# A change to a kernel

A Trainium2 kernel in raw Bass. Each change is traced through the code before it is run; then its result is given, and at the end why.

## The inputs

From the reference program:

~~~python
kernel_name = 'mk_early_fusion_d1_tok_img256_r4_36b31c'
~~~

The reference program's inputs, by name, type and shape:

~~~text
x: float32 [64, 64, 64, 64]
txt: float32 [64, 128, 64]
L0_tok_ln_q_w: float32 [64]
L0_tok_ln_q_b: float32 [64]
L0_tok_Wq: float32 [64, 64]
L0_tok_ln_kv_w: float32 [64]
L0_tok_ln_kv_b: float32 [64]
L0_tok_Wkv: float32 [128, 64]
L0_tok_proj_w: float32 [64, 64]
L0_tok_proj_b: float32 [64]
L0_attn_gamma: float32 [64]
L0_attn_beta: float32 [64]
L0_attn_Wq: float32 [64, 256]
L0_attn_Wk: float32 [64, 256]
L0_attn_Wv: float32 [64, 256]
L0_attn_Wg: float32 [64, 256]
L0_attn_bg: float32 [256]
L0_attn_Wo: float32 [256, 64]
L0_attn_bo: float32 [64]
L0_ffn_route_id: int32 [64]
L0_ffn_Wi: float32 [128, 64]
L0_ffn_bi: float32 [128]
L0_ffn_Wr: float32 [2, 16, 128, 128]
L0_ffn_br: float32 [2, 16, 128]
L0_ffn_Ws: float32 [2, 1, 128, 128]
L0_ffn_bs: float32 [2, 1, 128]
L0_ffn_Wo: float32 [64, 128]
L0_ffn_bo: float32 [64]
~~~

## The kernel

This version passes the check below. Parts that the changes do not touch are left out, as marked.

~~~python
from contextlib import ExitStack
import numpy as np
import concourse.bass as bass
from concourse import mybir
ALU = mybir.AluOpType
ACT = mybir.ActivationFunctionType
AX = mybir.AxisListType.X
F32 = mybir.dt.float32
F16 = mybir.dt.float16
I32 = mybir.dt.int32
NEWTON = 3
ROOT_FACTOR = 0.375
PAIRS, RING = 32, 4
P = 128
# ... lines 15 to 19 left out
def spread(ap, axis, count):
    ap = ap.unsqueeze(axis)
    shape = list(ap.shape)
    shape[axis] = count
    return ap.to_broadcast(shape)
# ... lines 25 to 31 left out
class Memory:
    def __init__(self, nc, stack, prefix=""):
        self.nc, self.stack, self.prefix = nc, stack, prefix
    def sb(self, name, shape, dtype=F32):
        return self.stack.enter_context(self.nc.sbuf_tensor(self.prefix + name, shape, dtype))
    def ps(self, name, shape, dtype=F32):
        return self.stack.enter_context(self.nc.psum_tensor(self.prefix + name, shape, dtype))
    def sem(self, name):
        return self.stack.enter_context(self.nc.semaphore(self.prefix + name))
# ... lines 41 to 43 left out
class SetupWeights:
    LOADS, SPLITS, OTHERS = 11, 8, 5
    FIRST, ALL = 13, 21
    def __init__(self, x, w, k, t, scratch, banks):
        C = 64
        self.x, self.w, self.k, self.bank = x, w, k, banks
# ... lines 50 to 66 left out
        self.vec, self.product, self.weights_moved = t.sem("vec"), t.sem("product"), t.sem("weights_moved")
# ... lines 68 to 94 left out
    def constants(self, pool):
# ... lines 96 to 103 left out
        pool.tensor_copy(self.k.ident16[:], self.k.ident[:]).then_inc(self.made, 1)
    def stepper(self, dve):
        def step(instruction):
            self.steps += 1
            instruction.then_inc(self.vec, 1)
            dve.wait_ge(self.vec, self.steps)
# ... lines 110 to 128 left out
    def prepare_split(self, dve):
# ... lines 130 to 132 left out
        split = [(self.k.w_qk[:, 0].rearrange("p (g a h c) -> p a g h c", g=4, a=2, h=2)[:, n],
# ... lines 134 to 142 left out
    def halves(self, dve, n, dst, src_of, scale=1.0):
        dve.wait_ge(self.product, n + 1)
        dve.tensor_scalar(dst[0:64, 0:64], src_of(0), scale, None, ALU.mult)
        dve.tensor_scalar(dst[64:128, 64:128], src_of(1), scale, None, ALU.mult).then_inc(self.weights_moved, 1)
# ... lines 147 to 154 left out
    def move_part(self, dve, n):
        step = self.stepper(dve)
        def copy(dst, src, scale=1.0):
            dve.wait_ge(self.product, n + 1)
            dve.tensor_scalar(dst, src, scale, None, ALU.mult).then_inc(self.weights_moved, 1)
        bank = self.bank[n % 2]
# ... lines 161 to 183 left out
    def turn_first(self, pe):
        pe.wait_ge(self.made, 2)
        pe.wait_ge(self.vec, self.FIRST)
        pe.transpose(self.next_bank(pe)[:, 0:128], self.wkv2[:].rearrange("p a b -> p (a b)"), self.k.ident[:]).then_inc(self.product, 1)
        pe.transpose(self.next_bank(pe)[:, 0:64], self.wq2[:].rearrange("p a b -> p (a b)"),
                     self.k.ident[0:64, 0:64]).then_inc(self.product, 1)
    def turn_part(self, pe, n):
        bank = self.next_bank(pe)
# ... lines 192 to 202 left out
        else:
            pe.wait_ge(self.vec, self.ALL)
            last = pe.transpose(bank[:, 0:32], self.brs[:], self.k.ident[0:32, 0:32])
        last.then_inc(self.product, 1)
def local_attention(nc, x, w, text_store, zT, k):
    ROOTING = 10
    with ExitStack() as stack:
# ... lines 210 to 224 left out
        top = t.sb("top", [P, 16])
        weight = t.sb("weight", [P, 256])
        inv = [t.sb(f"inv{i}", [P, 16]) for i in range(2)]
# ... lines 228 to 235 left out
        logit, var, half_sq, denom = l_bank[:, 0:256], l_bank[:, 256:324], l_bank[:, 324:392], l_bank[:, 392:408]
# ... lines 237 to 249 left out
        top_ready, shifted, exp_ready = t.sem("top_ready"), t.sem("shifted"), t.sem("exp_ready")
        weight_ready, denom_ready, inv_ready = t.sem("weight_ready"), t.sem("denom_ready"), t.sem("inv_ready")
        v_mm, wv_done, agg_part, agg_ready = t.sem("v_mm"), t.sem("wv_done"), t.sem("agg_part"), t.sem("agg_ready")
# ... lines 253 to 289 left out
        with nc.Block() as block:
# ... lines 291 to 320 left out
            def _(pool):
# ... lines 322 to 343 left out
                def normalise(u, half):
# ... lines 345 to 347 left out
                    pool.tensor_tensor(agg_n[:].rearrange("p (g d) -> p g d", d=8),
                                       agg[:].rearrange("p (g d) -> p g d", d=8),
                                       spread(inv[half][:], 2, 8), ALU.mult).then_inc(agg_n_ready, 1)
                def weigh_text(r):
# ... lines 352 to 354 left out
                    pool.tensor_tensor(part, part, spread(k.gamma_row[:], 1, 2), ALU.mult).then_inc(text_weighted, 1)
                    pool.wait_ge(text_weighted, r + 1)
                    pool.tensor_tensor(part, part, spread(k.beta_row[:], 1, 2), ALU.add).then_inc(text_done, 1)
                def second_text_part(m):
                    pool.wait_ge(text_hi, m + 1)
                    pool.tensor_tensor(text_split[m][:, :, 1, :], k.h_tok[:, 16 * m:16 * m + 16, 2, :], text_split[m][:, :, 0, :],
                                       ALU.subtract).then_inc(text_split_ready, 1)
# ... lines 362 to 380 left out
            def _(act):
                load_half(act, x, k, 0, 0, 0)
                load_half(act, x, k, 0, 0, 1)
                def reorder(r, slot, half, i):
                    s2 = slot % 2
                    act.wait_ge(x_loaded[s2][half], 16 * (r // 2) + 16)
                    if i == 0:
                        wait(act, v_mm, 8 * (r - RING) + 4 * half + 4)
# ... lines 389 to 393 left out
                def square_pixels(r, slot, half, img, part):
# ... lines 395 to 397 left out
                    bank = square_banks(r, half, part)[img]
# ... lines 399 to 410 left out
                def affine_means(r):
# ... lines 412 to 414 left out
                    act.activation(q_hatT[:], q_bank[:, 0:256], ACT.Identity, bias=k.lnq_b[:, 0:1],
                                   scale=k.lnq_w[:, 0:1]).then_inc(q_hatT_ready, 1)
                def move_queries(r, slot):
                    wait(act, kq_done, 8 * (r - 2) + 8)
                    act.wait_ge(q_mm, r + 1)
                    act.activation(q[slot % 2][:].rearrange("p a b -> p (a b)"), q_bank[:, 256:512], ACT.Copy).then_inc(q_ready, 1)
                def exponential(u):
                    act.wait_ge(shifted, u + 1)
                    act.activation(logit, logit, ACT.Exp).then_inc(exp_ready, 1)
                def turned(u):
                    act.wait_ge(agg_turned, u + 1)
                    wait(act, proj_mm, u)
                    act.activation(aggT[:], token_bank(u)[:, 0:P], ACT.Copy).then_inc(aggT_ready, 1)
                def first_text_part(m):
                    act.wait_ge(text_done, 8 * m + 8)
                    act.wait_ge(feat_done, 2 * PAIRS)
                    act.wait_ge(v_mm, 4 * (2 * PAIRS - 4))
                    act.activation(text_split[m][:, :, 0, :], k.h_tok[:, 16 * m:16 * m + 16, 2, :], ACT.Copy).then_inc(text_hi, 1)
                def move_text(m, a):
                    act.wait_ge(text_turned, 2 * m + a + 1)
                    act.wait_ge(v_mm, 4 * (2 * PAIRS - 6))
                    act.wait_ge(feat_done, 2 * PAIRS)
                    act.activation(zT[:, 16 * m + 8 * a:16 * m + 8 * a + 8, 2 * P:3 * P], text_bank, ACT.Copy).then_inc(text_moved, 1)
                def normalise_text(b):
                    act.wait_ge(text_ready, 1)
                    act.activation(k.h_tok[:, b, 2, :], k.h_tok[:, b, 2, :], ACT.Identity, bias=text_shift[:, b:b + 1],
                                   scale=text_rstd[:, b:b + 1]).then_inc(text_normed, 1)
# ... lines 442 to 510 left out
            def _(pe):
# ... lines 512 to 533 left out
                def prepare_b(r):
                    pe.wait_ge(q_hat_ready, r + 1)
                    for half in range(2):
                        last = pe.transpose(q_bank[:, P * half:P * half + P], q_hat[:, P * half:P * half + P], k.ident[:])
# ... lines 538 to 550 left out
                def values(u, slot, half, i):
                    if u < LATE or 4 * (u - LATE) + i < 3:
                        wait(pe, wv_done, min(4 * u + i, 4 * LATE))
                        if u >= LATE and i > 0:
                            pe.wait_ge(summed_squares[i - 1], 4 * PAIRS)
                    else:
                        pe.wait_ge(wv_done, 4 * u + i - 2)
                    bank = value_bank(u, i)
                    for j in range(4):
                        last = pe.matmul(bank[:, j, :], patches(slot, half, i, j), k.w_v[:],
                                         start=True, stop=True)
                    last.then_inc(v_mm, 1)
# ... lines 563 to 569 left out
                def turn(u):
# ... lines 571 to 573 left out
                    pe.transpose(token_bank(u)[:, 0:P], agg_n[:], k.ident[:]).then_inc(agg_turned, 1)
                def project(u, slot, half):
                    pe.wait_ge(aggT_ready, u + 1)
                    bank = token_bank(u)
                    pe.matmul(bank[:, P:2 * P], aggT[:], k.w_proj[:], start=True, stop=False)
                    pe.matmul(bank[:, P:2 * P], feat_ch[slot][:, half, :], k.mean_ident[:], start=False, stop=True).then_inc(proj_mm, 1)
                def sum_last(half, i):
                    pe.wait_ge(wv_done, 4 * LAST + i + 1)
                    pe.wait_ge(kq_done, 4 * LAST + 4)
                    for n in range(4 * i, 4 * i + 4):
                        last = pe.matmul(last_sum, k.ident[:], wv[half][:, n], start=(n == 0), stop=(n == 15))
                    if i == 3:
                        last.then_inc(last_summed, 1)
                def body(r, slot, halves=(0, 1)):
                    for half in halves:
# ... lines 589 to 596 left out
                        if unit_in(u - 1):
                            values(u - 1, prev, other, 0)
# ... lines 599 to 602 left out
                        if unit_in(u - 1):
                            values(u - 1, prev, other, 1)
                        if unit_in(u):
                            keys(u, slot, half, 3)
                        if unit_in(u - 1):
                            values(u - 1, prev, other, 2)
# ... lines 609 to 618 left out
                        if unit_in(u - 1):
                            values(u - 1, prev, other, 3)
# ... lines 621 to 628 left out
                def empty(slot):
                    values(LAST, at(slot, -1), 1, 0)
                    turn_text(2, 0)
                    values(LAST, at(slot, -1), 1, 1)
                    values(LAST, at(slot, -1), 1, 2)
                    turn_text(2, 1)
                    values(LAST, at(slot, -1), 1, 3)
# ... lines 636 to 645 left out
                pe.wait_ge(setup.vec, 3)
# ... lines 647 to 674 left out
            def _(dve):
# ... lines 676 to 706 left out
                def normalise_means(r, slot):
                    view = "p (g c) -> p g c"
                    dve.wait_ge(rstd_ready, r + 1)
                    dve.scalar_tensor_tensor(out=q_hat[:].rearrange(view, g=4), in0=q_bank[:, 256:512].rearrange(view, g=4),
                                             scalar=ROOT_FACTOR / 16, in1=spread(rstd[slot % 2][:, 32:34].rearrange("p g m -> p (g m)"), 2, 64),
                                             op0=ALU.mult, op1=ALU.mult).then_inc(q_hat_ready, 1)
                def score(u, r, slot, half, i):
                    dve.wait_ge(k_mm, 4 * u + i + 1)
                    dve.wait_ge(q_ready, r + 1)
                    dve.tensor_tensor(kq[:, 4 * i:4 * i + 4, :], k_bank[i % 2][:],
                                      spread(q[slot % 2][:, half, :], 1, 4), ALU.mult).then_inc(kq_done, 1)
                def sum_scores(u, part):
# ... lines 719 to 721 left out
                    dve.tensor_reduce(logit[:, P * part:P * part + P],
                                      kq[:, 8 * part:8 * part + 8].rearrange("p n (h d) -> p (n h) d", d=8), AX, ALU.add).then_inc(logits_raw, 1)
                def scale_logits(u, slot, half):
                    dve.wait_ge(logits_raw, 2 * u + 2)
                    rs = rstd[slot % 2][:, 16 * half:16 * half + 16].rearrange("p g m -> p (g m)")
                    dve.tensor_tensor(logit.rearrange("p (a h) -> p a h", h=8), logit.rearrange("p (a h) -> p a h", h=8),
                                      spread(rs, 2, 8), ALU.mult).then_inc(logits_ready, 1)
                def find_top(u):
                    dve.wait_ge(logits_ready, u + 1)
                    dve.tensor_reduce(top[:], logit.rearrange("p (n g) -> p g n", g=16), AX, ALU.max).then_inc(top_ready, 1)
                def shift(u):
                    dve.wait_ge(top_ready, u + 1)
                    dve.tensor_tensor(logit.rearrange("p (n g) -> p n g", g=16), logit.rearrange("p (n g) -> p n g", g=16),
                                      spread(top[:], 1, 16), ALU.subtract).then_inc(shifted, 1)
                def weights(u, slot, half):
                    dve.wait_ge(exp_ready, u + 1)
                    wait(dve, wv_done, 4 * u)
                    rs = rstd[slot % 2][:, 16 * half:16 * half + 16].rearrange("p g m -> p (g m)")
                    dve.tensor_tensor(weight[:].rearrange("p (a h) -> p a h", h=8), logit.rearrange("p (a h) -> p a h", h=8),
                                      spread(rs, 2, 8), ALU.mult).then_inc(weight_ready, 1)
                def denominators(u):
                    dve.wait_ge(exp_ready, u + 1)
                    dve.tensor_reduce(denom, logit.rearrange("p (n g) -> p g n", g=16), AX, ALU.add).then_inc(denom_ready, 1)
                def invert(u, half):
                    dve.wait_ge(denom_ready, u + 1)
                    wait(dve, agg_n_ready, u - 1)
                    dve.reciprocal(inv[half][:], denom).then_inc(inv_ready, 1)
                def weigh(u, half, i):
                    dve.wait_ge(v_mm, 4 * u + i + 1)
                    dve.wait_ge(weight_ready, u + 1)
                    wait(dve, agg_ready, u - 1)
                    dve.tensor_tensor(wv[half][:, 4 * i:4 * i + 4, :].rearrange("p n (h d) -> p (n h) d", d=8),
                                      value_bank(u, i)[:].rearrange("p n (h d) -> p (n h) d", d=8),
                                      spread(weight[:, 64 * i:64 * i + 64], 2, 8), ALU.mult).then_inc(wv_done, 1)
# ... lines 756 to 788 left out
                def divide_last(half):
# ... lines 790 to 792 left out
                    dve.tensor_tensor(agg_n[:].rearrange("p (g d) -> p g d", d=8), last_sum.rearrange("p (g d) -> p g d", d=8),
                                      spread(inv[half][:], 2, 8), ALU.mult).then_inc(agg_n_ready, 1)
                def body(r, slot, halves=(0, 1)):
                    for half in halves:
# ... lines 797 to 807 left out
                        if now:
                            score(u, r, slot, half, 0)
# ... lines 810 to 818 left out
                        if now:
                            score(u, r, slot, half, 1)
# ... lines 821 to 826 left out
                        if now:
                            score(u, r, slot, half, 2)
# ... lines 829 to 848 left out
                        if now:
                            score(u, r, slot, half, 3)
# ... lines 851 to 865 left out
                score(0, 0, 0, 0, 0)
                for r in range(18, 25):
                    measure_text(r)
                score(0, 0, 0, 0, 1)
                for r in range(25, PAIRS):
                    measure_text(r)
                score(0, 0, 0, 0, 2)
                sum_scores(0, 0)
                score(0, 0, 0, 0, 3)
                text_roots()
                body(0, 0, (1,))
                over_pairs(body, 1)
def tied_scores(nc, zT, h_half, h_stores, h_source, k):
    GROUPS, CHUNKS, TEXT = 16, 12, 4
# ... lines 880 to 894 stand in the diff
        projected, moved_a, moved_v, summed = t.sem("projected"), t.sem("moved_a"), t.sem("moved_v"), t.sem("summed")
        vec, exp_ready, att_turned, att_used = t.sem("vec"), t.sem("exp_ready"), t.sem("att_turned"), t.sem("att_used")
        h_loaded = t.sem("h_loaded")
        PARTS = (2, 0, 1)
        UNITS = [(g, j) for j in PARTS for g in range(4)]
        TURNS, LATE = {2: (4,), 3: (5, 6), 5: (8,), 6: (9,), 7: (10,)}, {4: 7, 8: 11}
        def place(m):
            return PARTS[m // 4], GROUPS * (m % 4)
        def per_token(tile, m):
            j, b = place(m)
            return tile[:].rearrange("p (j b) -> p j b", j=2)[:, j, b:b + GROUPS].unsqueeze(2).to_broadcast([P, GROUPS, 64])
        def move(eng, u, a, done, op):
            eng.wait_ge(projected, 16 * u + a + 1)
            wait(eng, summed, u - 1)
            for kind in range(2):
                last = op(qk[u % 2][:, kind, :, :, 4 * a:4 * a + 4],
                          bank[a % 4][:, :, kind].rearrange("p s h c -> p c h s"))
            last.then_inc(done, 1)
        with nc.Block() as block:
            @block.sync
            def _(sp):
# ... lines 916 to 918 left out
                sp.wait_ge(centred, CHUNKS - TEXT)
# ... lines 920 to 922 left out
            def _(pool):
                for n in range(CHUNKS - TEXT):
                    z = normed[(n + TEXT) % 3]
                    pool.wait_ge(scaled, n + 1)
                    pool.tensor_tensor(z[:], z[:], spread(k.gamma_row[:], 1, GROUPS), ALU.mult).then_inc(weighted, 1)
                    pool.wait_ge(weighted, n + 1)
                    pool.tensor_tensor(z[:], z[:], spread(k.beta_row[:], 1, GROUPS), ALU.add).then_inc(norm_ready, 1)
            @block.tensor
            def _(pe):
                def turn(m):
                    pe.wait_ge(split_ready, m - TEXT + 1)
                    for a in range(2):
                        wait(pe, z_moved, 2 * (m - TEXT - 1) + a + 1)
                        for i in range(8):
                            last = pe.transpose(turn_bank[a][:, i, :], split[m % 2][:, 8 * a + i].rearrange("p s c -> p (s c)"), k.ident16[:])
                        last.then_inc(turned, 1)
                def project(u, part_of):
                    g, j = UNITS[u]
                    for s in range(16 * part_of, 16 * part_of + 16):
                        a = s // 4
                        if s % 16 == 0:
                            wait(pe, z_moved, 2 * (4 * PARTS.index(j) + part_of - TEXT) + 2)
# ... lines 945 to 947 left out
                        for part in range(2):
                            last = pe.matmul(bank[a % 4][:, s % 4].rearrange("p k h c -> p (k h c)"),
                                             zT[:, s, P * j:P * j + P], k.w_qk[:, part, P * g:P * g + P],
# ... lines 951 to 953 left out
                def score_sums(u, first, count):
# ... lines 955 to 958 left out
                    for c in range(first, first + count):
                        for h in range(2):
                            last = pe.matmul(s_bank[64 * h:64 * h + 64, g], q[:, 0, c, h], q[:, 1, c, h],
# ... lines 962 to 964 left out
                pe.matmul(s_bank[:].rearrange("p g t -> p (g t)"), k.ident[0:1, :], k.ident[0:1, 1:2].to_broadcast([1, 256]),
# ... lines 966 to 968 left out
                for u in range(1, len(UNITS)):
                    for n in range(4):
                        if n == 3 and u in LATE:
                            turn(LATE[u])
                        project(u, n)
                    score_sums(u - 1, 0, 16)
                    for m in TURNS.get(u, ()):
# ... lines 976 to 984 stand in the diff
                    wait(act, norm_ready, m - TEXT + 1)
                    wait(act, turned, 2 * (m - TEXT - 1))
                    act.activation(split[m % 2][:, :, 0, :], normed[m % 3][:], ACT.Copy).then_inc(hi_ready, 1)
                def move_turned(m):
                    j, b = place(m)
                    for a in range(2):
                        act.wait_ge(turned, 2 * (m - TEXT) + a + 1)
                        act.activation(zT[:, b + 8 * a:b + 8 * a + 8, P * j:P * j + P], turn_bank[a][:], ACT.Copy).then_inc(z_moved, 1)
                def moves(u, columns):
                    for a in columns:
                        move(act, u, a, moved_a, lambda o, i: act.activation(o, i, ACT.Copy, scale=1.0 / 64))
                moves(0, range(0, 16, 2))
                for u in range(1, len(UNITS)):
# ... lines 998 to 1003 left out
                    else:
                        turns = TURNS.get(u, ())
                        moves(u, (0, 2, 4, 6))
                        for m in turns[:1]:
                            first_part(m)
                        moves(u, (8, 10, 12, 14))
                        for m in turns[1:]:
# ... lines 1011 to 1018 stand in the diff
                def step(instruction):
                    instruction.then_inc(rooting, 1)
                    count[0] += 1
                    dve.wait_ge(rooting, count[0])
                def centre(m):
                    j, b = place(m)
                    if m >= TEXT + 3:
                        dve.wait_ge(split_ready, m - TEXT - 2)
                    dve.tensor_tensor(normed[m % 3][:], k.h_tok[:, b:b + GROUPS, j, :], per_token(mean, m), ALU.subtract).then_inc(centred, 1)
                def scale(m):
                    z = normed[m % 3]
                    dve.wait_ge(centred, m - TEXT + 1)
                    dve.tensor_tensor(z[:], z[:], per_token(rstd, m), ALU.mult).then_inc(scaled, 1)
                def second_part(m):
                    dve.wait_ge(hi_ready, m - TEXT + 1)
                    dve.tensor_tensor(split[m % 2][:, :, 1, :], normed[m % 3][:], split[m % 2][:, :, 0, :],
                                      ALU.subtract).then_inc(split_ready, 1)
# ... lines 1036 to 1051 left out
                def normalise(m):
                    centre(m)
                    scale(m)
# ... lines 1055 to 1065 left out
                scale(4)
                for u in range(2, len(UNITS)):
                    if u == 2:
# ... lines 1069 to 1075 left out
                        scale(6)
                    elif u == 3:
# ... lines 1078 to 1080 left out
                        scale(7)
# ... lines 1082 to 1084 left out
                    elif u == 4:
# ... lines 1086 to 1090 left out
                        scale(8)
                        moves(u, (13, 15))
                    elif u < 8:
# ... lines 1094 to 1096 left out
                        second_part(u + 3)
                        moves(u, (9, 11))
                        scale(u + 4)
                        moves(u, (13, 15))
                    elif u == 8:
                        moves(u, (1, 3))
                        second_part(11)
                        moves(u, range(5, 16, 2))
# ... lines 1105 to 1138 stand in the diff
        rstd = [t.sb(f"ffn_rstd{i}", [P, 2 * CH]) for i in range(2)]
        normed = [t.sb(f"ffn_normed{i}", [P, CH, 64]) for i in range(4)]
        split = [t.sb(f"ffn_split{i}", [P, CH, 2, 64], F16) for i in range(4)]
        v_bank = t.ps("value_bank", [P, 2, 256])
        g_bank = t.ps("gate_bank", [P, 64, CH])
# ... lines 1144 to 1151 stand in the diff
        hi_ready, split_ready, z_turned, z_moved = t.sem("hi_ready"), t.sem("split_ready"), t.sem("z_turned"), t.sem("z_moved")
        h_stored, joined, bias_joined = t.sem("h_stored"), t.sem("joined"), t.sem("bias_joined")
        late_centred, late_split, late_moved = t.sem("late_centred"), t.sem("late_split"), t.sem("late_moved")
        expert_turned, expert_moved = t.sem("expert_turned"), t.sem("expert_moved")
        late_r_bank = g_bank[:].rearrange("p t l -> p (t l)").rearrange("p (l c) -> p l c", c=64)
        late_z_bank = dict(zip(range(19, CHUNKS), [b[:].rearrange("p a b -> p (a b)").bitcast(F16).rearrange("p (l t) -> p l t", t=P)
                                                   for b in (o_bank[2], o_bank[3], v_bank, o_bank[0], o_bank[1])]))
        expert_bank = z_bank[:].rearrange("p l t -> p (l t)").bitcast(F32).rearrange("p (e c) -> p e c", e=4)
        def over_chunks(body):
            for n in range(CHUNKS):
                body(n, n % 2)
        def room(m):
            return m % 2 if m < CHUNKS - 4 else (m + 2) % 4
        def inside(n):
            return 0 <= n < CHUNKS
        z_tokens = zT[:].rearrange("p b l -> p (b l)").rearrange("p (t l) -> p t l", l=192)
        zcols = zT[:].rearrange("p b l -> p (b l)").rearrange("p (t l) -> p l t", l=192)
        z_rows = zT[:].rearrange("p b l -> p (b l)").rearrange("p (t l) -> p t l", l=192)
        with nc.Block() as block:
            @block.sync
            def _(sp):
                sp.dma_start(k.w_exp[:, :, 0:P], experts).then_inc(k.experts_loaded, 16)
                for n in range(0, CHUNKS, 4):
                    sp.wait_ge(added, n + 4)
                    sp.dma_start(h_store[:, n * CH:n * CH + 4 * CH, :], h_half[:, n * CH:n * CH + 4 * CH, :]).then_inc(h_stored, 16)
                sp.wait_ge(h_stored, 16 * (CHUNKS // 4))
            @block.gpsimd
            def _(pool):
                def bias_part(n):
                    part = h_half[:, 64 * n:64 * n + 64, :]
                    pool.tensor_tensor(part, part, spread(k.attn_bo_row[:], 1, 64), ALU.add).then_inc(biased, 1)
                bias_part(0)
                for n in range(2):
                    pool.tensor_tensor(k.w_shared[:, n, :], k.w_shared[:, n, :], k.ident[:], ALU.add).then_inc(joined, 1)
                pool.wait_ge(joined, 2)
                pool.wait_ge(k.experts_loaded, 16)
                for n in range(2):
                    part = k.w_exp[:, 16 * n:16 * n + 16, 0:P]
                    pool.tensor_tensor(part, part, spread(k.w_shared[:, n, :], 1, 16), ALU.add).then_inc(joined, 1)
# ... lines 1191 to 1193 left out
                def second_part(m):
                    pool.wait_ge(hi_ready, m + 1)
                    part = split[room(m)]
                    pool.tensor_tensor(part[:, :, 1, :], normed[room(m)][:], part[:, :, 0, :], ALU.subtract).then_inc(split_ready, 1)
                def centre(m):
                    pool.wait_ge(measured, 4 * m + 4)
                    mean = k.stats[:, 4 * m:4 * m + 4, :, 1].rearrange("p g m -> p (g m)")
                    pool.tensor_tensor(normed[room(m)][:], h_half[:, m * CH:m * CH + CH, :], spread(mean, 2, 64),
                                       ALU.subtract).then_inc(late_centred, 1)
# ... lines 1203 to 1212 left out
            def _(pe):
                def project_values(n, a):
                    wait(pe, v_ready, 4 * n + a)
                    for i in range(2):
                        for part in range(2):
                            last = pe.matmul(v_bank[:, i], zcols[:, n * CH + 2 * a + i, :], k.w_vg[:, part, 0:256],
                                             start=(part == 0), stop=(part == 1))
                    last.then_inc(v_mm, 1)
                def project_gates(n, q):
                    half, side = q // 2, q % 2
                    wait(pe, gate_ready, 4 * n + q)
                    for part in range(2):
                        last = pe.matmul(g_bank[:], k.w_vg[:, part, 256 + P * half:256 + P * half + P],
                                         z_tokens[:, 64 * side:64 * side + 64, n * CH:n * CH + CH],
                                         start=(part == 0), stop=(part == 1))
                    last.then_inc(g_mm, 1)
                def mix(n, par, unit):
                    half, first = unit // 2, unit % 2 * (CH // 2)
                    pe.wait_ge(v_ready, 4 * n + 4)
                    wait(pe, gated_ready, UNITS * (n - 1) + unit + 1)
                    for i in range(CH // 2):
                        for h in range(4):
                            head = 4 * half + h
                            last = pe.matmul(o_bank[unit][32 * h:32 * h + 32, i], v[par][:, first + i, 32 * head:32 * head + 32],
                                             k.att_blocks[:, head], start=True, stop=True)
                    last.then_inc(mixed, 1)
                def output(n, par):
                    pe.wait_ge(gated_ready, UNITS * n + UNITS)
                    bank = r_bank
                    if n == CHUNKS - 1:
                        pe.wait_ge(gate_ready, 4 * CHUNKS)
                        bank = late_r_bank
                    else:
                        wait(pe, added, n)
                    for i in range(CH):
                        for half in range(2):
                            for side in (slice(0, 64), slice(64, 128)):
                                last = pe.matmul(bank[side, i], gatedT[par][:, half, i, side], k.attn_wo[:, half],
                                                 start=(half == 0), stop=(half == 1))
                    last.then_inc(out_mm, 1)
                def turn_experts(a):
                    pe.wait_ge(joined, 3 + a // 4)
                    wait(pe, expert_moved, a)
                    for i in range(4):
                        last = pe.transpose(expert_bank[:, i], k.w_exp[:, 4 * a + i, 0:P], k.ident[:])
                    last.then_inc(expert_turned, 1)
                def turn_normed(m, par):
# ... lines 1260 to 1262 left out
                    wait(pe, z_moved, m)
                    for i in range(CH):
                        last = pe.transpose(z_bank[:, i, :], split[par][:, i].rearrange("p s c -> p (s c)"), k.ident16[:])
                    last.then_inc(z_turned, 1)
                def turn_late(m):
                    for i in range(CH):
                        last = pe.transpose(late_z_bank[m][:, i, :], split[room(m)][:, i].rearrange("p s c -> p (s c)"), k.ident16[:])
# ... lines 1270 to 1277 stand in the diff
                        if a == 2 and inside(n - 2):
                            output(n - 2, par)
                        if a == 3 and inside(n - 6):
                            turn_normed(n - 6, par)
                        if a < 3 and 3 <= n and 3 * (n - 3) + a < 8:
                            turn_experts(3 * (n - 3) + a)
                over_chunks(body)
# ... lines 1285 to 1300 left out
            def _(act):
                def values(n, par, a):
                    act.wait_ge(v_mm, 4 * n + a + 1)
                    wait(act, mixed, 4 * (n - 2) + 4)
                    act.activation(v[par][:, 2 * a:2 * a + 2], v_bank[:], ACT.Copy, scale=1.0 / 64).then_inc(v_ready, 1)
                def open_gates(n, par, q):
                    half, side = q // 2, q % 2
                    act.wait_ge(g_mm, 4 * n + q + 1)
                    wait(act, gated_ready, UNITS * (n - 2) + UNITS)
                    act.activation(gate[par][:, half, 64 * side:64 * side + 64], g_bank[:], ACT.Sigmoid, bias=k.bg_col[:, half:half + 1],
                                   scale=1.0 / 64).then_inc(gate_ready, 1)
                def move_experts(a):
                    act.wait_ge(expert_turned, a + 1)
                    act.activation(k.w_exp[:, 4 * a:4 * a + 4, 0:P], expert_bank, ACT.Copy).then_inc(expert_moved, 1)
                def first_part(m):
                    act.wait_ge(norm_ready, m + 1)
                    if m not in (20, 21):
                        wait(act, z_turned, m - 1 if m < 20 else m - 3)
                    act.activation(split[room(m)][:, :, 0, :], normed[room(m)][:], ACT.Copy).then_inc(hi_ready, 1)
                def move_normed(m):
                    act.wait_ge(z_turned, m + 1)
                    act.activation(z_rows[:, :, m * CH:m * CH + CH], z_bank[:].rearrange("p l t -> p t l"), ACT.Copy).then_inc(z_moved, 1)
                def move_late(m):
                    act.wait_ge(z_turned, m + 1)
# ... lines 1325 to 1332 stand in the diff
                            move_normed(n - 7)
                        if a == 3 and inside(n - 5):
                            first_part(n - 5)
                over_chunks(body)
                move_normed(17)
                first_part(19)
                move_normed(18)
                move_late(19)
                for m in range(20, CHUNKS):
# ... lines 1342 to 1346 left out
            def _(dve):
# ... lines 1348 to 1352 left out
                def multiply(n, par, unit):
                    half, first = unit // 2, unit % 2 * (CH // 2)
                    dve.wait_ge(gate_ready, 4 * n + 2 * half + 2)
                    wait(dve, out_mm, n - 1)
                    dve.wait_ge(mixed, UNITS * n + unit + 1)
                    dve.tensor_tensor(gatedT[par][:, half, first:first + CH // 2], o_bank[unit][:],
                                      gate[par][:, half].rearrange("p t i -> p i t")[:, first:first + CH // 2], ALU.mult).then_inc(gated_ready, 1)
                def add(n):
                    dve.wait_ge(out_mm, n + 1)
                    dve.wait_ge(biased, n // 8 + 1)
                    bank = r_bank[:] if n < CHUNKS - 1 else late_r_bank
                    dve.tensor_tensor(h_half[:, n * CH:n * CH + CH, :], h_half[:, n * CH:n * CH + CH, :], bank, ALU.add).then_inc(added, 1)
                def measure(n, i):
                    dve.wait_ge(added, n + 1)
                    group = n * (CH // 2) + i
                    dve.bn_stats(k.stats[:, group:group + 1].rearrange("p g m s -> p (g m s)"),
                                 h_half[:, n * CH + 2 * i:n * CH + 2 * i + 2, :].rearrange("p m c -> p c m")).then_inc(measured, 1)
                def roots(g, part):
                    if part == 0:
                        dve.wait_ge(measured, 8 * g + 8)
                        step(dve.tensor_scalar(var[:], k.stats[:, CH * g:CH * g + CH, :, 2].rearrange("p g m -> p (g m)"), 1.0 / 64, EPS,
# ... lines 1374 to 1379 left out
                def centre(m):
# ... lines 1381 to 1383 left out
                    dve.tensor_tensor(normed[room(m)][:], h_half[:, m * CH:m * CH + CH, :], spread(mean, 2, 64), ALU.subtract).then_inc(centred, 1)
                def scale(m):
                    dve.wait_ge(centred, m + 1)
                    dve.wait_ge(rstd_ready, m // 2 + 1)
                    dve.tensor_tensor(normed[room(m)][:], normed[room(m)][:], spread(rstd[m // 2 % 2][:, m % 2 * CH:m % 2 * CH + CH], 2, 64),
                                      ALU.mult).then_inc(norm_ready, 1)
                def late_scale(m):
# ... lines 1391 to 1395 left out
                    part = normed[room(m)]
                    dve.tensor_tensor(part[:], part[:], spread(rstd4[:, CH * (m - 20):CH * (m - 20) + CH], 2, 64), ALU.mult).then_inc(norm_ready, 1)
                def late_second_part(m):
                    dve.wait_ge(hi_ready, m + 1)
                    part = split[room(m)]
                    dve.tensor_tensor(part[:, :, 1, :], normed[room(m)][:], part[:, :, 0, :], ALU.subtract).then_inc(late_split, 1)
                def body(n, par):
                    for a in range(4):
                        if inside(n - 4) and n % 2 == 0:
                            roots((n - 4) // 2, a)
                        if inside(n - 1):
                            multiply(n - 1, 1 - par, a)
                        if a == 1 and inside(n - 5):
                            centre(n - 5)
                        if a == 2 and inside(n - 5):
                            scale(n - 5)
# ... lines 1412 to 1419 left out
                scale(19)
# ... lines 1421 to 1424 left out
                dve.wait_ge(measured, 4 * CHUNKS)
# ... lines 1426 to 1431 left out
                for m in range(20, CHUNKS):
# ... lines 1433 to 1436 left out
                dve.tensor_copy(z_rows[:, :, 22 * CH:22 * CH + CH], late_z_bank[22].rearrange("p l t -> p t l")).then_inc(late_moved, 1)
def feed_forward(nc, zT, h_dram, out, k):
    B, L, RING = 64, 384, 4
    with ExitStack() as stack:
# ... lines 1441 to 1445 left out
        bank = [[t.ps(f"ff_bank{n}_{i}", [P, 512]) for i in range(2)] for n in range(4)]
# ... lines 1447 to 1464 left out
        with nc.Block() as block:
# ... lines 1466 to 1491 left out
            def _(pe):
                def layer(n, b, slot):
                    par = slot % 2
                    dst = bank[n][par]
                    wait(pe, relu[n], b - 1)
                    if n == 0:
                        tokens = zT.rearrange("p (b a) l -> p b a l", a=2)[:, bass.ds(b, 1)]
# ... lines 1499 to 1501 left out
                    else:
                        pe.wait_ge(relu[n - 1], b + 1)
                        pe.wait_ge(selected, b + 1)
                        last = pe.matmul(dst[:, 0:L], w_sel[slot][:, n - 1, 0:P], hid[n - 1][par][:], start=True, stop=True)
                    last.then_inc(mm[n], 1)
                def last_layer(b, slot):
                    pe.wait_ge(relu[2], b + 2)
                    wait(pe, final_ready, b - 2)
                    for row in range(2):
                        for j in range(3):
                            for side in range(2):
                                last = pe.matmul(bank[3][slot // 2][64 * side:64 * side + 64, 192 * row + 64 * j:192 * row + 64 * j + 64],
                                                 hid[2][slot + row][:, P * j + 64 * side:P * j + 64 * side + 64], k.ffn_wo[:],
# ... lines 1515 to 1524 left out
            def _(act):
                def relu_of(n, b, slot):
                    par = slot % 2
                    act.wait_ge(mm[n], b + 1)
                    wait(act, mm[n + 1], b - 1 if n == 0 else b - 3)
                    bias = k.bi[:, 0:1] if n == 0 else w_sel[slot][:, n - 1, P:P + 1]
                    act.activation(hid[n][par if n == 0 else slot][:], bank[n][par][:, 0:L], ACT.Relu, bias=bias,
                                   scale=1.0 / 64 if n == 0 else 1.0).then_inc(relu[n], 1)
# ... lines 1533 to 1538 left out
            def _(dve):
                def hidden(b, slot):
                    par = slot % 2
                    dve.wait_ge(mm[1], b + 1)
                    wait(dve, mm[2], b - 1)
                    dve.tensor_scalar(hid[1][par][:], bank[1][par][:, 0:L], w_sel[slot][:, 0, P:P + 1], 0.0,
                                      ALU.add, ALU.max).then_inc(relu[1], 1)
                def finish(b, slot):
                    pair = slot // 2
                    dve.wait_ge(res_ready[pair], count(16, b, slot))
                    dve.tensor_tensor(res[pair][:], res[pair][:], spread(k.ffn_bo_row[:], 1, 6), ALU.add).then_inc(res_biased, 2)
# ... lines 1550 to 1553 left out
                    dve.tensor_tensor(final[pair][:], bank[3][pair][:, 0:384].rearrange("p (j c) -> p j c", j=6),
# ... lines 1555 to 1561 left out
class Kept:
    def __init__(self, m):
        sb = m.sb
        self.ident, self.ident16, self.parity = sb("ident", [P, P]), sb("ident16", [P, P], F16), sb("parity", [P, 2])
# ... lines 1566 to 1571 left out
        self.bg_col, self.attn_wo = sb("bg_col", [P, 2]), sb("attn_wo", [P, 2, 64])
        self.w_qk, self.w_vg = sb("w_qk", [P, 2, 512], F16), sb("w_vg", [P, 2, 512], F16)
        self.wi_hi, self.wi_lo, self.ffn_wo = sb("wi_hi", [P, P], F16), sb("wi_lo", [P, P], F16), sb("ffn_wo", [P, 64])
# ... lines 1575 to 1578 left out
def early_fusion(nc, x, w, out):
    B, L, C = 64, 384, 64
# ... lines 1581 to 1583 left out
    with ExitStack() as outer:
# ... lines 1585 to 1587 left out
        k.h_tok = tokens_buffer[:].rearrange("p (b j c) -> p b j c", j=3, c=C)
        h_half = tokens_buffer[:].rearrange("p (l c) -> p l c", c=C)
        zT = m.sb("zT", [P, B, L], F16)
        room = zT[:].rearrange("p b l -> p (b l)").bitcast(F32)
        with ExitStack() as early:
            t = Memory(nc, early)
            k.x_half = [[room[:, 2048 * (2 * i + n):2048 * (2 * i + n) + 2048] for n in range(2)] for i in range(2)]
            k.first_pixels = room[:, 8192:12288].rearrange("p (i a h w b) -> p i a h w b", i=4, a=2, h=2, b=2)
# ... lines 1596 to 1601 stand in the diff
        tied_output(nc, zT, h_half, h2_dram.rearrange(halves, a=2), w["ffn_Wr"].rearrange("l e o i -> o (l e) i"), k)
        z2 = zT[:].rearrange("p b l -> p (b l)").rearrange("p (t l) -> p t l", t=P)
        feed_forward(nc, z2, h2_dram, out, k)
_OUT = (64, 384, 64)
def kernel(**inputs):
    from concourse import bacc
    from concourse.bass_utils import run_bass_kernel_spmd
    nc = bacc.Bacc("TRN2", target_bir_lowering=False, num_devices=1)
# ... lines 1610 to 1619 left out
~~~

## The check

Each version is built for the chip and then run in the instruction-level simulator with its race detector on. The run must end, and the outputs must be finite and agree with the reference within bounds. A version can fail by a data race, a semaphore race, a deadlock, NaN or inf, wrong values, a read of memory that it has not written, or a refusal by the build. The simulator fills memory that was never written with NaN and refuses most reads of bytes that still belong to an earlier tile.

## Change 1, to the kernel above

~~~diff
--- before.py
+++ after.py
@@ -880,15 +880,19 @@
     with ExitStack() as stack:
         t = Memory(nc, stack)
         var, root, half_sq, rstd, mean = (t.sb(n, [P, 128]) for n in ("attn_var", "attn_root", "attn_half_sq", "attn_rstd", "attn_mean"))
-        normed = [t.sb(f"attn_normed{i}", [P, GROUPS, 64]) for i in range(3)]
-        split = [t.sb(f"attn_split{i}", [P, GROUPS, 2, 64], F16) for i in range(2)]
+        normed = [k.first_room[:, 1024 * i:1024 * i + 1024].rearrange("p (b c) -> p b c", c=64) for i in range(3)]
+        split = [k.first_room[:, 3072:4096].bitcast(F16).rearrange("p (b s c) -> p b s c", s=2, c=64),
+                 t.sb("attn_split1", [P, GROUPS, 2, 64], F16)]
         qk = [t.sb(f"qk{i}", [P, 2, 32, 2, 64]) for i in range(2)]
         score, top, denom, inv = t.sb("score", [P, 4, 64]), t.sb("stop", [P, 4]), t.sb("sdenom", [P, 4]), t.sb("sinv", [P, 4])
         att2 = t.sb("att2", [P, 4, 64, 2])
         bank = [t.ps(f"qk_bank{i}", [P, 4, 2, 2, 32]) for i in range(4)]
         s_bank = t.ps("score_bank", [P, 4, 64])
         turn_bank = [t.ps(f"attn_turn{i}", [P, 8, P], F16) for i in range(2)]
-        t_bank = [b[:].rearrange("p s k h c -> p (s k h c)") for b in bank]
+        att_bank = t.ps("att_bank", [P, 4, P])
+        first_values = [b[:].rearrange("p s k h c -> p (s k h c)").rearrange("p (i c) -> p i c", i=2) for b in bank]
+        first_gates = [b[:].rearrange("p i t -> p (i t)").bitcast(F32).rearrange("p (t l) -> p t l", l=8) for b in turn_bank]
+        z_tokens = zT[:].rearrange("p b l -> p (b l)").rearrange("p (t l) -> p t l", l=192)
         stored, rooting = t.sem("stored"), t.sem("rooting")
         centred, scaled, weighted, norm_ready = t.sem("centred"), t.sem("scaled"), t.sem("weighted"), t.sem("norm_ready")
         hi_ready, split_ready, turned, z_moved = t.sem("hi_ready"), t.sem("split_ready"), t.sem("turned"), t.sem("z_moved")
@@ -976,9 +980,21 @@
                         turn(m)
                     score_sums(u - 1, 16, 16)
                 score_sums(len(UNITS) - 1, 0, 32)
-                pe.wait_ge(vec, 6)
+                pe.wait_ge(z_moved, 2 * (CHUNKS - TEXT))
+                for a in range(4):
+                    for i in range(2):
+                        for part in range(2):
+                            last = pe.matmul(first_values[a][:, i], z_tokens[:, :, 2 * a + i], k.w_vg[:, part, 0:256],
+                                             start=(part == 0), stop=(part == 1))
+                    last.then_inc(k.v_mm, 1)
+                for side in range(2):
+                    for part in range(2):
+                        last = pe.matmul(first_gates[side], k.w_vg[:, part, 256:256 + P], z_tokens[:, 64 * side:64 * side + 64, 0:8],
+                                         start=(part == 0), stop=(part == 1))
+                    last.then_inc(k.g_mm, 1)
+                pe.wait_ge(vec, 5)
                 for g in range(4):
-                    pe.transpose(t_bank[g][:, 0:P], att2[:, g].rearrange("p t a -> p (t a)"), k.ident[:]).then_inc(att_turned, 1)
+                    pe.transpose(att_bank[:, g], att2[:, g].rearrange("p t a -> p (t a)"), k.ident[:]).then_inc(att_turned, 1)
             @block.scalar
             def _(act):
                 def first_part(m):
@@ -1011,8 +1027,19 @@
                             first_part(m)
                         for m in turns:
                             move_turned(m)
-                act.wait_ge(vec, 3)
-                act.activation(score[:], score[:], ACT.Exp).then_inc(exp_ready, 1)
+                def first_value(a):
+                    act.wait_ge(k.v_mm, a + 1)
+                    act.activation(k.first_v[:, 2 * a:2 * a + 2], first_values[a], ACT.Copy, scale=1.0 / 64).then_inc(k.v_ready, 1)
+                first_value(0)
+                first_value(1)
+                act.wait_ge(vec, 2)
+                act.activation(score[:], score[:], ACT.Exp, scale=32 ** -0.5 * 384 ** -0.5).then_inc(exp_ready, 1)
+                first_value(2)
+                first_value(3)
+                for side in range(2):
+                    act.wait_ge(k.g_mm, side + 1)
+                    act.activation(k.first_gate[:, 0, 64 * side:64 * side + 64], first_gates[side], ACT.Sigmoid, bias=k.bg_col[:, 0:1],
+                                   scale=1.0 / 64).then_inc(k.gate_ready, 1)
             @block.vector
             def _(dve):
                 count = [0]
@@ -1105,34 +1132,29 @@
                     else:
                         moves(u, range(1, 16, 2))
                 dve.wait_ge(summed, len(UNITS))
-                scale_of = 32 ** -0.5 * 384 ** -0.5
-                dve.tensor_scalar(score[:], s_bank[:], scale_of, None, ALU.mult).then_inc(vec, 1)
+                dve.tensor_reduce(top[:], s_bank[:], AX, ALU.max).then_inc(vec, 1)
                 dve.wait_ge(vec, 1)
-                dve.tensor_reduce(top[:], score[:], AX, ALU.max).then_inc(vec, 1)
-                dve.wait_ge(vec, 2)
-                dve.tensor_tensor(score[:], score[:], spread(top[:], 2, 64), ALU.subtract).then_inc(vec, 1)
+                dve.tensor_tensor(score[:], s_bank[:], spread(top[:], 2, 64), ALU.subtract).then_inc(vec, 1)
                 dve.wait_ge(exp_ready, 1)
                 dve.tensor_reduce(denom[:], score[:], AX, ALU.add).then_inc(vec, 1)
+                dve.wait_ge(vec, 3)
+                dve.reciprocal(inv[:], denom[:]).then_inc(vec, 1)
                 dve.wait_ge(vec, 4)
-                dve.reciprocal(inv[:], denom[:]).then_inc(vec, 1)
-                dve.wait_ge(vec, 5)
                 for a in range(2):
                     last = dve.tensor_tensor(att2[:, :, :, a], score[:], spread(inv[:], 2, 64), ALU.mult)
                 last.then_inc(vec, 1)
-                for g in range(4):
-                    dve.wait_ge(att_turned, g + 1)
-                    for h in range(2):
-                        last = dve.tensor_tensor(k.att_blocks[:, 2 * g + h].rearrange("p (s a) -> p s a", a=2),
-                                                 spread(t_bank[g][:, 64 * h:64 * h + 64], 2, 2),
-                                                 spread(k.parity[:], 1, 64), ALU.mult)
-                    last.then_inc(att_used, 1)
+                dve.wait_ge(att_turned, 4)
+                for half in range(2):
+                    dve.tensor_tensor(k.att_blocks[:, 4 * half:4 * half + 4].rearrange("p g (s a) -> p (g s) a", a=2),
+                                      spread(att_bank[:, 2 * half:2 * half + 2].rearrange("p g t -> p (g t)"), 2, 2),
+                                      spread(k.parity[:], 1, 256), ALU.mult).then_inc(att_used, 1)
 def tied_output(nc, zT, h_half, h_store, experts, k):
     CH, CHUNKS = 8, 24
     UNITS = 4
     with ExitStack() as stack:
         t = Memory(nc, stack)
-        v = [t.sb(f"v{i}", [P, CH, 256]) for i in range(2)]
-        gate = [t.sb(f"gate{i}", [P, 2, P, CH]) for i in range(2)]
+        v = [k.first_v, t.sb("v1", [P, CH, 256])]
+        gate = [k.first_gate, t.sb("gate1", [P, 2, P, CH])]
         gatedT = [t.sb(f"gatedT{i}", [P, 2, CH, P]) for i in range(2)]
         var4, root4, half_sq4, rstd4 = (t.sb(n, [P, 4 * CH]) for n in ("ffn_var", "ffn_root", "ffn_half_sq", "ffn_rstd4"))
         var, root, half_sq = var4[:, 0:2 * CH], root4[:, 0:2 * CH], half_sq4[:, 0:2 * CH]
@@ -1144,8 +1166,7 @@
         o_bank = [t.ps(f"o_bank{i}", [P, CH // 2, P]) for i in range(UNITS)]
         r_bank = t.ps("r_bank", [P, CH, 64])
         z_bank = t.ps("z_bank", [P, CH, P], F16)
-        v_mm, g_mm, v_ready = t.sem("v_mm"), t.sem("g_mm"), t.sem("v_ready")
-        gate_ready = t.sem("gate_ready")
+        v_mm, g_mm, v_ready, gate_ready = k.v_mm, k.g_mm, k.v_ready, k.gate_ready
         mixed, gated_ready = t.sem("mixed"), t.sem("gated_ready")
         out_mm, added, biased, measured = t.sem("out_mm"), t.sem("added"), t.sem("biased"), t.sem("measured")
         rooting, rstd_ready, centred, norm_ready = t.sem("rooting"), t.sem("rstd_ready"), t.sem("centred"), t.sem("norm_ready")
@@ -1270,8 +1291,10 @@
                     last.then_inc(z_turned, 1)
                 def body(n, par):
                     for a in range(4):
-                        project_values(n, a)
-                        project_gates(n, a)
+                        if n > 0:
+                            project_values(n, a)
+                        if n > 0 or a > 1:
+                            project_gates(n, a)
                         if a < 2 and inside(n - 1):
                             mix(n - 1, 1 - par, 2 * a)
                             mix(n - 1, 1 - par, 2 * a + 1)
@@ -1325,8 +1348,10 @@
                     act.activation(z_rows[:, :, m * CH:m * CH + CH], late_z_bank[m].rearrange("p l t -> p t l"), ACT.Copy).then_inc(z_moved, 1)
                 def body(n, par):
                     for a in range(4):
-                        values(n, par, a)
-                        open_gates(n, par, a)
+                        if n > 0:
+                            values(n, par, a)
+                        if n > 0 or a > 1:
+                            open_gates(n, par, a)
                         if a < 3 and 3 <= n and 3 * (n - 3) + a < 8:
                             move_experts(3 * (n - 3) + a)
                         if a == 0 and inside(n - 7):
@@ -1596,6 +1621,10 @@
             k.x_loaded = [[t.sem(f"x_loaded{i}_{n}") for n in range(2)] for i in range(2)]
             local_attention(nc, x, w, h_dram[:, 2 * P:3 * P, :], zT, k)
         k.att_blocks = m.sb("att_blocks", [P, 8, P])
+        k.first_room = m.sb("first_room", [P, 4096])
+        k.first_v = k.first_room[:, 0:2048].rearrange("p (l c) -> p l c", c=256)
+        k.first_gate = k.first_room[:, 2048:4096].rearrange("p (h t l) -> p h t l", h=2, l=8)
+        k.v_mm, k.g_mm, k.v_ready, k.gate_ready = m.sem("v_mm"), m.sem("g_mm"), m.sem("v_ready"), m.sem("gate_ready")
         stores = [(h_dram[:, P * j:P * j + P, :].rearrange("b t c -> t b c"), k.h_tok[:, :, j, :]) for j in range(2)]
         tied_scores(nc, zT, h_half, stores, h_dram.rearrange(halves, a=2), k)
         k.w_exp = m.sb("w_exp", [P, 32, P + 1])
~~~

### Trace

1. The diff, hunk by hunk.
 - `tied_scores` memory: `normed[0..2]` and `split[0]` become views of `k.first_room`. `t_bank` goes and `att_bank` (2 KiB of PSUM) arrives. `first_values` views the four `bank` tiles, `first_gates` views the two `turn_bank` tiles, and `z_tokens` views `zT`.
 - PE tail: a wait on `z_moved`, 16 value matmuls (`k.v_mm`), 4 gate matmuls (`k.g_mm`), `vec` 6→5, and transposes into `att_bank`.
 - ACT tail: four value moves, Exp with a scale, and two sigmoids (`k.v_ready`, `k.gate_ready`).
 - DVE tail: the scaling instruction goes, `vec` is renumbered, and `att_blocks` is written in two halves (`att_used`).
 - `tied_output`: `v[0]` and `gate[0]` are views of the room, four semaphores come from `k`, and PE and ACT bodies skip work for n=0.
 - `early_fusion`: allocates `first_room` (16 KiB per partition) and four semaphores.

2. SBUF space. In `tied_scores`, three `normed` tiles (16·64·4 = 4096 bytes each) and one `split` (16·2·64·2 = 4096) leave, 16384 bytes. `first_room` adds 4096·4 = 16384, so the net is 0. In `tied_output`, `v0` (8·256·4 = 8192) and `gate0` (2·128·8·4 = 8192) leave, net 0 again. Only `feed_forward` grows, by 16 KiB. `tied_output` needs at least v1 8 + gate1 8 + gatedT 16 + normed 8 + split 8 = 48 KiB beyond the same kept tiles plus the room. The `feed_forward` tiles whose uses are visible (`hid`, 1.5 KiB apiece; `w_sel`, about 1 KiB per slot; `res`, `final`) are far smaller. Its declarations are left out, but nothing shown points to overflow.

3. PSUM space. Four `bank` tiles (4·2·2·32 = 512 fp32 each), `s_bank` 1 KiB, two `turn_bank` tiles (8·128·2 = 2 KiB) and `att_bank` 2 KiB. With one bank per tile that is 4+1+2+1 = 8 banks, exactly full. Would `turn_bank` straddle a bank after the 1 KiB `s_bank`, so that a 512-column gate matmul crosses banks? In the passing code `turn(m)` is followed by `score_sums(u - 1, 16, 16)`, which writes `s_bank` while ACT reads all of `turn_bank` in `move_turned`, with no printed wait between them. Under packed allocation these would share a bank, and the Trainium skill (PSUM page) calls that a collision. The passing check therefore points to separate banks.

4. Room aliasing. `first_v` is floats 0:2048, over `normed[0]` and `normed[1]`. `first_gate` is 2048:4096, over `normed[2]` and `split[0]`. `split[0]` is 1024 fp32 = 2048 fp16 = 16·2·64, so the shape fits. Can `first_value(0)` overwrite a live `normed`? The last chunks m=9, 10, 11 use slots 0, 1, 2. The final reader of each is DVE's `second_part`, which increments `split_ready`. `turn(11)` waits `split_ready` ≥ 8, its transposes increment `turned`, ACT's `move_turned` waits `turned` and increments `z_moved`, and PE waits `2 * (CHUNKS - TEXT)` = 16. Only then come `k.v_mm` and ACT's `act.wait_ge(k.v_mm, a + 1)`. Earlier pool writes precede via `norm_ready`. For `split[0]`, the last reader is `turn(10)`, whose completion raised `turned` before the same chain. Closed.

5. Does `z_moved` reach 16? `TURNS` names 4,5,6,8,9,10 and `LATE` names 7,11: eight chunks of two increments. The passing `project` already waits for 2·(8+3−4)+2 = 16. ACT's branch for `LATE` is left out, yet that wait shows its moves exist, before ACT's tail. The text columns were moved in `local_attention`. All of `zT` is thus written before `z_tokens` is read.

6. Reuse of `bank` by `first_values`. Are the last projections moved out? `score_sums(len(UNITS) - 1, 0, 32)` reads `q[:, 0, c, h]`, all 64 s of unit 11, so every column move must precede it; its wait lines are left out, and the data need it. It comes earlier on PE than the new matmuls. Shape: 512 fp32 as (2, 256); matmul output `first_values[a][:, i]` is 256 columns. Each i runs start then stop before the next i starts, so clearing the bits harms no open group. `turn_bank` was last read by the move that raised `z_moved` to 16, so the gate matmuls, 64·8 = 512 fp32 each, are ordered too.

7. Engine legality. Stationary `z_tokens[:, :, 2a+i]` is [128,128] fp16, equal to `zcols[:, 2a+i, :]` in `project_values` at n=0. The gate operands equal `project_gates(0, 0)` and `(0, 1)`: half 0, weights 256:384, bias column 0. Who writes `w_vg` and `bg_col`? Their writing lines are left out. `SetupWeights`, run on PE and DVE in `local_attention`, is an earlier phase, and `tied_output` reads both with no load wait of its own. No printed `tied_scores` line writes them.

8. The `vec` chain. Top raises 1; DVE waits 1; subtract raises 2; ACT waits 2 and runs Exp; DVE waits `exp_ready`; denom raises 3; wait 3; reciprocal raises 4; wait 4; `att2` raises 5; PE waits 5. Each dependent pair has its wait. exp(scale·(s−max)) with a positive scale equals the former order. The subtract has one PSUM input, which the PSUM page allows.

9. Could the new order deadlock? After its wait on `z_moved`, PE issues six groups into six separate banks without waiting for ACT between them, then waits `vec` 5. ACT takes values 0 and 1, then waits `vec` 2, which needs only `summed`. DVE needs only Exp. No cycle exists. Concurrent accesses fall in different banks: ACT on `bank`, DVE on `s_bank`, PE on the others.

10. `att_blocks`. Four fp32 transposes fill 128 columns each of `att_bank`, and DVE waits `att_turned` ≥ 4, so no DVE read meets a PE write in that bank. Index check, half 1, element 150: g = 2+1 = 3, h = 0, s = 22; destination block 4 + 150//64 = 6 = 2·3+0. The map agrees. Output, PSUM input and parity all have shape (256, 2). `att_used` falls from 4 increments to 2; no printed line waits on it.

11. `tied_output`, first trips. Entry values: `v_mm` 4, `v_ready` 4, `g_mm` 2, `gate_ready` 2. n=0, a=2: `project_gates` waits `gate_ready` ≥ 2, met; `open_gates` waits `g_mm` ≥ 3, raised by that matmul. a=3: `gate_ready` ≥ 3, `g_mm` ≥ 4. n=1, a=0: `project_values` waits `v_ready` ≥ 4, met, and ACT waits `v_mm` ≥ 5. `mix(0)` waits `v_ready` ≥ 4. n=2 rewrites `v[0]` after `mixed` ≥ 4 and `gate[0]` after `gated_ready` ≥ 4. At n=23, `v_mm` ends at 96 and `gate_ready` at 4·24, the value `output` waits for. Each semaphore keeps one incrementing engine per phase.

12. View handling. `normed[m % 3][:]` and `v[par][:, first + i, ...]` now index views, as `expert_bank[:, i]` already does. `.bitcast(F16)` is taken on a slice at float 3072 rather than on a whole tensor; byte offset 12288 is aligned, and the builder's handling is not printed. `first_room` comes after the `early` stack closes and stays in the outer one, so no later tile takes its bytes.

13. Weighing. No fault was found. The riskiest access is `first_value(0)` writing over `normed[0]`, closed by `pe.wait_ge(z_moved, 2 * (CHUNKS - TEXT))` ahead of `k.v_mm`. What remains: the loading of `bg_col`, PSUM placement and the sliced bitcast. The forecast is that the version passes.

Verdict before the run: it passes the check (chance of passing: 86 in 100).

### Result

The version passed the check. It also gave the right result on a Trainium2 chip.

## Why change 1 passed

A near version failed with a data race:

~~~text
PsumBankConflict: PSUM bank conflict (core 0): DVE READ(att_bank) and the earlier PE WRITE(att_bank) both use PSUM bank 7, partitions 0-31, and nothing orders them: the earlier instruction is PE instruction #9073 and engine DVE is only synchronized with PE instructions through #9071.
Prior Instruction I-21059 :  PE Matmult out=[dt.float32@att_bank_set+384:[[512, 128], [1, 128]]] in=[dt.float32@ident_set:[[128, 128], [1, 128]], dt.float32@att2_set+384:[[512, 128], [1, 128]]] start_tensor_calc=True stop_tensor_calc=True is_transpose=True tile_size=(128, 128) tile_position=(0, 0)  update:S[att_turned]++1
[cut]
~~~

From that version to this one:

~~~diff
--- before.py
+++ after.py
@@ -1144,6 +1144,6 @@
                     last = dve.tensor_tensor(att2[:, :, :, a], score[:], spread(inv[:], 2, 64), ALU.mult)
                 last.then_inc(vec, 1)
+                dve.wait_ge(att_turned, 4)
                 for half in range(2):
-                    dve.wait_ge(att_turned, 2 * half + 2)
                     dve.tensor_tensor(k.att_blocks[:, 4 * half:4 * half + 4].rearrange("p g (s a) -> p (g s) a", a=2),
                                       spread(att_bank[:, 2 * half:2 * half + 2].rearrange("p g t -> p (g t)"), 2, 2),
~~~

The easiest place to break was the new `att_bank`. The old code gave each transpose its own tile, `t_bank[g]`; change 1 puts all four into one PSUM bank (4·128 fp32 = 2 KiB). DVE reading columns 0:256 while PE still writes columns 256:512 is then a conflict, although the columns are disjoint. `dve.wait_ge(att_turned, 4)` stands before the loop, so both DVE reads follow the fourth transpose.

The near version waited `2 * half + 2`, which is 2 for the first half. Its message says that DVE was synchronized with PE only through #9071, while #9073 writes `att_bank` at +384, the columns of g = 3. #9071 is likely the transpose of g = 1. The rule, one bank and one quadrant at a time for two engines, comes from the message; the PSUM page of the Trainium skill states it for the chip and adds that disjoint columns do not help.

The other new risk, writing `first_v` and `first_gate` over `normed` and `split[0]`, is held by `pe.wait_ge(z_moved, 2 * (CHUNKS - TEXT))` = 16, ahead of every `k.v_mm` and `k.g_mm` increment.

The trace in hindsight. The forecast was right. Step 10 decided it: `att_turned` ≥ 4 keeps DVE out of the bank while PE writes; step 4 closed the room's reuse.

Step 9 is false in "ACT on `bank`, DVE on `s_bank`, PE on the others": PE also writes the four `bank` tiles through `first_values`, and ACT also reads `turn_bank` through `first_gates`. `act.wait_ge(k.v_mm, a + 1)` and `act.wait_ge(k.g_mm, side + 1)` order these, so its conclusion stands. Its "DVE needs only Exp" also leaves out `dve.wait_ge(att_turned, 4)`; PE reaches those transposes after `vec` 5, which DVE raises before that wait, so there is still no cycle.

Steps 2, 5, 6 and 7 leaned on left-out lines, and step 12 on the builder's handling, which is not printed. The pass settles SBUF space, the sliced bitcast and the sources of `w_vg` and `bg_col`. The message's bank 7 agrees with step 3's count of eight full banks.

To carry over. When outputs that had separate PSUM tiles are packed into one bank, check that the read on another engine is ordered with every write into that bank and quadrant (it waits for the write, or the write waits for it), not merely with the writes of the columns it reads.
